# A change to a kernel

A Trainium2 kernel in raw Bass. Each change is traced through the code before it is run; then its result is given, and at the end why.

## The inputs

From the reference program:

~~~python
kernel_name = 'mk_flamingo_gated_d1_seqx_r2_793fd1'
~~~

The reference program's inputs, by name, type and shape:

~~~text
x: float32 [4, 1024, 1024]
ctx_1024: float32 [4, 1024, 512]
g_xattn: float32 [1]
g_ffn: float32 [1]
L0_xattn_in_proj_w: float32 [1024, 512]
L0_xattn_conv_w: float32 [1024, 4]
L0_xattn_conv_b: float32 [1024]
L0_xattn_x_proj_w: float32 [64, 1024]
L0_xattn_dt_proj_w: float32 [1024, 32]
L0_xattn_dt_proj_b: float32 [1024]
L0_xattn_A_log: float32 [1024, 16]
L0_xattn_D: float32 [1024]
L0_ffn_gate_w: float32 [32, 1024]
L0_ffn_gate_bias: float32 [32]
L0_ffn_w1: float32 [32, 1024, 512]
L0_ffn_w2: float32 [32, 512, 1024]
L0_ffn_w3: float32 [32, 1024, 512]
L0_ffn_shared_gate: float32 [1024, 1024]
L0_ffn_shared_up: float32 [1024, 1024]
L0_ffn_shared_down: float32 [1024, 1024]
~~~

## The kernel

This version passes the check below. Parts that the changes do not touch are left out, as marked.

~~~python
from contextlib import ExitStack
import concourse.bass as bass
from concourse import mybir
P = 128
B, L, DM = 4, 1024, 512
DI, NST, DR, DC = 1024, 16, 32, 4
H, F, FS = 1024, 512, 1024
NE, TOPK, NG, TG = 32, 4, 4, 2
CAP = 2 * (2 * 512 * TOPK // NE)
NT = B * L
SCALE, EPS = 2.0, 1e-5
ET = DI // P
KD = DM // P
KH = H // P
TT = NT // P
ST = NE * CAP // P
TPE = CAP // P
HB = 512
NEWTON = 3
ROOT = 3 + 3 * NEWTON
CHOICE = 21
ROUTE = CHOICE + 5
DROPPED = 1 << 16
TB = 32
NC = L // TB
GN = 4
NH = NST // 2
# ... lines 28 to 33 stand in the diff
F32R = mybir.dt.float32r
I32 = mybir.dt.int32
U32 = mybir.dt.uint32
AX = mybir.AxisListType.X
def after(eng, sem, value):
    if isinstance(value, int):
        if value > 0:
            eng.wait_ge(sem, value)
    else:
        assert value.min_val > 0
        eng.wait_ge(sem, value)
def turns(eng, n, body, last=False, first=1):
    for i in range(first):
        body(i)
    with eng.Fori(first, n - last) as i:
# ... lines 49 to 54 stand in the diff
        ctx.callback(self.give_back)
    def give_back(self):
        self.nc.clear_and_free_semaphores(self)
        self.nc.all_engine_barrier()
    def __call__(self, name):
        self.append(self.nc.alloc_semaphore(name))
        return self[-1]
class Steps:
    def __init__(self, eng, sem, per):
        self.eng, self.sem, self.per, self.n, self.turn = eng, sem, per, 0, 0
    def start(self, turn):
        self.turn, self.n = turn, 0
    def resume(self, turn, n):
        self.turn, self.n = turn, n
    def end(self):
        assert self.n == self.per, (self.n, self.per)
    def then(self, ins, gate=None):
        ins.then_inc(self.sem, 1)
        self.n += 1
        self.eng.wait_ge(self.sem, self.turn * self.per + self.n)
        if gate is not None:
            self.eng.sem_inc(gate, 1)
def inverse_root(st, dve, y, var, tmp):
    st.then(dve.tensor_scalar(tmp[:, 0:1], var, EPS, None, ALU.add))
    st.then(dve.tensor_scalar(tmp[:, 1:2].bitcast(I32), tmp[:, 0:1].bitcast(I32), 1, None, ALU.arith_shift_right))
    st.then(dve.tensor_scalar(y.bitcast(I32), tmp[:, 1:2].bitcast(I32), -1.0, float(0x5F3759DF), ALU.mult, ALU.add))
    for _ in range(NEWTON):
        st.then(dve.scalar_tensor_tensor(out=tmp[:, 1:2], in0=y, scalar=y, in1=tmp[:, 0:1], op0=ALU.mult, op1=ALU.mult))
        st.then(dve.tensor_scalar(tmp[:, 1:2], tmp[:, 1:2], -0.5, 1.5, ALU.mult, ALU.add))
        st.then(dve.tensor_tensor(y, y, tmp[:, 1:2], ALU.mult))
def inverse_roots(st, dve, y, var, tmp):
    st.then(dve.tensor_scalar(tmp[:, 0, :], var, EPS, None, ALU.add))
    st.then(dve.tensor_scalar(tmp[:, 1, :].bitcast(I32), tmp[:, 0, :].bitcast(I32), 1, None, ALU.arith_shift_right))
    st.then(dve.tensor_scalar(y.bitcast(I32), tmp[:, 1, :].bitcast(I32), -1.0, float(0x5F3759DF), ALU.mult, ALU.add))
    for _ in range(NEWTON):
        st.then(dve.tensor_tensor(tmp[:, 1, :], y, y, ALU.mult))
        st.then(dve.tensor_tensor(tmp[:, 1, :], tmp[:, 1, :], tmp[:, 0, :], ALU.mult))
        st.then(dve.tensor_scalar(tmp[:, 1, :], tmp[:, 1, :], -0.5, 1.5, ALU.mult, ALU.add))
# ... lines 93 to 99 stand in the diff
        USILU, XP, DT, LOG, DUT = 1, 1, ET + 1, ET + 3, ET + 5
        def z_steps(g):
            if g < ET:
                a = 1 + 3 * (g // 2) + g % 2
                return (a, a), (a + 1, a + 1)
            a = 13 + (g - ET) * 5 // 2
            if a + 3 >= Q:
                return (a, a), (a + 1, a + 1)
            if a + 3 >= Q - 1:
                return (a, a), (a + 1, a + 2)
            return (a, a + 1), (a + 2, a + 3)
        counted = {ZG * g + i: (z_steps(g)[0][i], z_steps(g)[1][i]) for g in range(Q // ZG) for i in range(ZG)}
        z_counted = [[k for k in range(Q) if counted[k][0] == s] for s in range(Q)]
        z_gated = [[k for k in range(Q) if counted[k][1] == s] for s in range(Q)]
        assert sum(map(len, z_gated)) == Q
        w_in = arena[:, 0:KD * DI].rearrange("p (k e) -> p k e", k=KD)
        w_x = sb("w_x", [P, ET, 3, XR])
        w_dts = sb("w_dt_split", [P, DI], F32R)
        conv_w = sb("conv_w", [P, ET, DC])
        conv_b = sb("conv_b", [P, ET])
        dt_b = sb("dt_b", [P, ET])
        a_neg = sb("a_neg", [P, ET, NST + 1])
        ctxT = arena[:, KD * DI:3 * KD * DI].rearrange("p (b k l) -> p b k l", b=2, k=KD)
        u = sb("u", [P, UR, L])
        xd = sb("xd", [XR, L])
        xds = sb("xd_split", [P, L], F32R)
        ebuf = sb("ebuf", [P, SR, L])
# ... lines 127 to 133 left out
        zero = sb("zero1", [P, ROW])
# ... lines 135 to 138 left out
        psX = [ctx.enter_context(nc.psum_tensor(f"psX{i}", [P, L], F32)) for i in range(2)]
        psV = ctx.enter_context(nc.psum_tensor("psV", [P, L], F32))
        psD = ctx.enter_context(nc.psum_tensor("psD", [P, HB], F32))
        psN = ctx.enter_context(nc.psum_tensor("psN", [P, HB], F32))
# ... lines 143 to 169 left out
        s_dust = [[sem(f"p1_du_stored{i}_{place}") for place in range(2)] for i in range(2)]
# ... lines 171 to 195 left out
        block = ctx.enter_context(nc.Block())
# ... lines 197 to 205 left out
        def u_at(q, start=0, size=L):
            return u[:, q % UR, start:start + size]
# ... lines 208 to 227 left out
        def _(sp):
# ... lines 229 to 254 left out
            def store_b(b, part, twin):
# ... lines 256 to 259 left out
                for k in range(P // TB):
                    band = dr["bT"][b, part]
                    diagonal = bass.AP(band.tensor, band.offset + twin * BAND * ROW + k * ET * NH,
                                       [[SKEW, TB], [TB * SKEW, 2], [1, ET * NH]])
                    sp.dma_start(diagonal, f32(bT[k::P // TB, part]).rearrange("t h j n -> t h (j n)")).then_inc(s_btst, 16)
# ... lines 265 to 270 left out
            def store_du(q):
                for part, ready in ((0, s_duhi), (1, s_dulo)):
                    sp.wait_ge(ready, q + 1)
                    sp.dma_start(dr["duT"][q, part].rearrange("t (k j) e -> (t k) j e", j=ET), f32(duT[du_place(q)][:, part]))\
                        .then_inc(s_dust[part][du_place(q)] if q < Q - 1 else early["du_last"], 16)
            def clear_b(b):
                sp.wait_ge(s_zero, 1)
                bands = dr["bT"][b].rearrange("c h z -> (c h z)").rearrange("(p r z) -> p r z", p=P, z=ROW)
                sp.dma_start(bands, zero[:].unsqueeze(1).to_broadcast([P, bands.shape[1], ROW])).then_inc(s_btz, 16)
            def zero_matrix(piece):
                sp.wait_ge(s_psx, (B - 1) * ET)
                sp.wait_ge(s_zero, 1)
                rows = f32(m0[:]).rearrange("p (r z) -> p r z", z=ROW)[:, TB // 2 + 4 * piece:TB // 2 + 4 * piece + 4]
                sp.dma_start(rows, zero[:].unsqueeze(1).to_broadcast([P, 4, ROW])).then_inc(s_mz, 16)
            def first_matrix():
                sp.wait_ge(s_mz, 16 * 4)
                sp.wait_ge(s_mzp, 1)
                sp.wait_ge(s_btst, 4 * P // TB * 16)
                for dst_, src_ in matrix_blocks(f32(m0[:]).rearrange("p (t r) -> p t r", t=TB), dr, 0, 0):
                    sp.dma_start(dst_, src_).then_inc(early["m"], 16)
            def first_du(part):
# ... lines 292 to 294 left out
                for twin in range(2):
                    sp.dma_start(f32(taps[part * 2 * TB + twin:(part + 1) * 2 * TB:2]), dr["duT"][0, twin]).then_inc(early["du"], 16)
# ... lines 297 to 347 left out
            sp.wait_ge(s_btst, 4 * P // TB * 16 * B)
# ... lines 349 to 352 left out
            for stored in s_dust:
                for place in range(2):
                    sp.wait_ge(stored[place], 16 * sum(du_place(q) == place for q in range(Q - 1)))
# ... lines 356 to 463 left out
        def _(act):
# ... lines 465 to 478 left out
            def b_head(b):
# ... lines 480 to 483 left out
                after(act, s_btst, b * 4 * P // TB * 16)
# ... lines 485 to 580 left out
        def _(dve):
# ... lines 582 to 632 left out
            def du_rest(q):
                dve.wait_ge(s_duhi, q + 1)
                after(dve, s_dust[1][du_place(q)], du_before(q) * 16)
                place = duT[du_place(q)]
                dve.tensor_tensor(place[:, 1], du_bank(q), f32(place[:, 0]), ALU.subtract).then_inc(s_dulo, 1)
# ... lines 638 to 650 left out
            def b_rest(b):
                dve.wait_ge(s_bthi, b + 1)
                after(dve, s_btst, b * 4 * P // TB * 16)
# ... lines 654 to 685 left out
            du_rest(DRAINED)
            correction(LAST - 2)
            du_rest(DRAINED + 1)
            correction(LAST - 1)
            delta(LAST - 2)
            delta(LAST - 1)
            for q in range(LAST, Q):
                correction(q)
                delta(q)
                du_rest(q - LAG)
                if q == LAST + 1:
                    b_rest(B - 1)
            for q in range(Q - LAG, Q):
                du_rest(q)
        @block.gpsimd
        def _(pool):
            def step(s):
                on_tile(s, LOG, lambda q: delta_and_du(pool, q) if q < TAIL else None)
            steps(step)
            pool.wait_ge(s_psx, Q)
            pool.memset(f32(m0[:, 0:TB * ROW // 2]), 0.0).then_inc(s_mzp, 1)
def matrix_blocks(m, dr, b, half):
    for part in range(2):
        for a in range(TB // BAND):
            band = dr["bT"][b, part, half]
            rows = bass.AP(band.tensor, band.offset + a * BAND * SKEW, [[BAND * ROW, 2 * BAND], [1, BAND * ROW]])
            p0 = part * 2 * TB + a * 2 * BAND
# ... lines 713 to 719 stand in the diff
        PARTS = 4
        CP = NC // PARTS
        CH = CP // 2
        HR = 4
        AHEAD, BEHIND = 3, 6
# ... lines 725 to 733 stand in the diff
        dl = sb("dl", [P, 2, L])
        dbu = sb("dbu", [P, 2, GN, L])
        h = sb("h", [P, HR, L])
        aux = sb("aux", [P, ET, P])
        da = [ctx.enter_context(nc.psum_tensor(f"da{i}", [P, L], F32)) for i in range(2)]
        psb = ctx.enter_context(nc.psum_tensor("psb", [P, CP, TB, GN], F32))
        psy = ctx.enter_context(nc.psum_tensor("psy", [P, ET, P], F32))
        ut = aux[:].rearrange("p t c -> p (t c)")
        def product_bank(k):
            if k < GN and k % 2:
                return psy[:].rearrange("p e (q n) -> p (e q) n", n=GN).rearrange("p (c t) n -> p c t n", t=TB)
            return psb[:]
        s_c = sem("p2_constants")
        s_gate = sem("p2_gate")
        s_zero = sem("p2_matrix_zero")
        s_m = [sem(f"p2_matrix_loaded{half}") for half in range(2)]
        s_du = [sem(f"p2_du_loaded{r}") for r in range(PARTS)]
        s_cl = [sem(f"p2_c_loaded{n}") for n in range(NST)]
        s_ld = [sem(f"p2_delta_loaded{i}") for i in range(2)]
        s_ut = sem("p2_u_loaded")
        s_szl = sem("p2_silu_loaded")
        s_gst = sem("p2_gated_stored")
        s_mm = sem("p2_input_multiplied")
        s_ev = sem("p2_input_copied")
        s_da = sem("p2_decay")
        s_scan = sem("p2_state")
        s_hc = sem("p2_state_times_c")
# ... lines 761 to 763 left out
        s_gated = sem("p2_gated")
        block = ctx.enter_context(nc.Block())
# ... lines 766 to 771 left out
        def _(sp):
# ... lines 773 to 776 left out
            def load_du(i, r):
                after(sp, s_mm, 2 * ((i - 1) * NST + NST - PARTS + r + 1) if i else 0)
                for part in range(2):
                    for twin in range(2):
                        sp.dma_start(f32(duT[part * 2 * TB + twin:(part + 1) * 2 * TB:2, r * CP:(r + 1) * CP, :]),
                                     dr["duT"][i, twin][:, r * CP:(r + 1) * CP, :]).then_inc(s_du[r], 16)
            def load_m(b, half):
                if b:
                    sp.wait_ge(s_mm, 2 * ((b * ET - 1) * NST + (half + 1) * NH))
                else:
                    sp.wait_ge(s_zero, 1)
                for dst_, src_ in matrix_blocks(f32((m0, m1)[half]).rearrange("p (t r) -> p t r", t=TB), dr, b, half):
                    sp.dma_start(dst_, src_).then_inc(s_m[half], 16)
# ... lines 790 to 792 left out
            def load_u(i):
                if i == 0:
                    sp.wait_ge(early["du_last"], 32)
# ... lines 796 to 800 left out
            def store(i):
                sp.wait_ge(s_gated, i + 1)
                sp.dma_start(dr["gated"][i // ET].rearrange("(t p) (e c) -> e p t c", p=P, c=P)[i % ET], aux[:])\
                    .then_inc(s_gst if i < NU - 1 else early["gated"], 16)
            def first_weights():
                sp.wait_ge(s_mm, 2 * ((NU - 1) * NST + NH))
                for mat, src_ in enumerate((io["w_sg"], io["w_su"])):
                    for half in range(2):
                        w0 = (2 * mat + half) * KH * HB // 2
                        sp.dma_start(arena[:, w0:w0 + KH * HB // 2].rearrange("p (k f) -> p k f", k=KH // 2),
                                     src_[:, 0:HB].rearrange("(h k p) f -> h p k f", h=2, p=P)[half]).then_inc(early["w3"][mat][half], 16)
            def first_tokens():
                sp.wait_ge(s_mm, 2 * SETS)
                sp.wait_ge(s_gst, 16 * ET)
                for t in range(2):
                    for i, src_ in enumerate((dr["gated"], io["x"])):
                        w0 = 2 * KH * HB + (2 * i + t) * H
                        sp.dma_start(arena[:, w0:w0 + H], src_.rearrange("b (t p) h -> (b t) p h", p=P)[t]).then_inc(early["x"][t], 16)
            load_delta(0)
            for n in range(FIRST):
                load_c(0, n)
            load_u(0)
            load_m(0, 1)
            for n in range(FIRST, NST):
                load_c(0, n)
            for i in range(NU):
                b = (i + 1) // ET
                turn = i % ET == ET - 1 and b < B
                turned = i % ET == 0 and i
                final = i == NU - 1
# ... lines 831 to 839 stand in the diff
                    load_u(i)
                if turned:
                    for n in range(12, NST):
# ... lines 843 to 849 stand in the diff
                        load_du(i + 1, r)
                load_silu(i)
                if final:
# ... lines 853 to 859 stand in the diff
        def _(act):
            act.dma_start(gate[:], io["g_x"].partition_broadcast(P)).then_inc(s_c, 16)
            def copy_input(k):
                if k >= SETS:
                    return
                g, r = k // GN, k % GN
                after(act, s_scan, (g - 1) * GN)
                for half in range(2):
                    act.wait_ge(s_mm, 2 * k + half + 1)
                    c0 = r * CP + half * CH
                    act.activation(dbu[:, g % 2].rearrange("p n (t c) -> p n t c", c=NC)[:, :, :, c0:c0 + CH],
                                   product_bank(k)[:, half * CH:(half + 1) * CH].rearrange("p c t n -> p n t c"),
                                   ACT.Copy).then_inc(s_ev, 1)
            def unit(i, n, k):
                if n == 0:
                    act.wait_ge(s_ld[i % 2], (i // 2) * 32 + 32)
                after(act, s_scan, k - 1)
                act.activation(da[k % 2][:, :], dl[:, i % 2, :], ACT.Exp, scale=ad[:, i % 2, n:n + 1]).then_inc(s_da, 1)
                copy_input(k + AHEAD)
                if k == GATED_AT:
                    act.wait_ge(s_c, 16)
                    act.activation(gate[:], gate[:], ACT.Tanh).then_inc(s_gate, 1)
                if n == 2:
                    after(act, s_skip, i)
                    act.activation(skip[:], ident[:], ACT.Copy, scale=ad[:, i % 2, NST:NST + 1]).then_inc(s_sk, 1)
            for k in range(AHEAD):
                copy_input(k)
            units(unit)
        @block.vector
        def _(dve):
# ... lines 890 to 904 left out
            dve.wait_ge(early["du_last"], 32)
# ... lines 906 to 908 left out
        def _(pool):
            pool.memset(f32(m1), 0.0).then_inc(s_zero, 1)
# ... lines 911 to 917 left out
        def _(pe):
            def multiply_b(k):
                i, g, r = k // NST, (k % NST) // GN, k % GN
                if g == 0:
                    if i:
                        pe.wait_ge(s_du[r], i * 64)
                    elif r == 0:
                        pe.wait_ge(early["du"], 64)
                half = k % (ET * NST) // NH
                if k == 0:
                    pe.wait_ge(early["m"], 2 * TB // BAND * 16)
                elif k % (ET * NST) in (0, NH):
                    pe.wait_ge(s_m[half], (i // ET + half) * 2 * TB // BAND * 16)
                for half in range(2):
                    after(pe, s_ev, 2 * ((k - 1 if k <= GN else k) - 1) + half + 1)
                    for j in range(half * CH, (half + 1) * CH):
                        mm = pe.matmul(product_bank(k)[:, j], duT[:, r * CP + j, :], m[g // 2][:, :, r * CP + j, g % 2 * GN:(g % 2 + 1) * GN], start=True, stop=True)
                    mm.then_inc(s_mm, 1)
            def add_state(k):
                i, n = k // NST, k % NST
                if n == 0:
                    after(pe, s_gated, i)
                pe.wait_ge(s_hc, k + 1)
                for t in range(ET):
                    mm = pe.matmul(psy[:, t, :], h[:, k % HR, t * P:(t + 1) * P], ident[:], is_transpose=True,
                                   start=(n == 0 and t % 4 == 0), stop=(n == NST - 1 and t % 4 == 3))
                mm.then_inc(s_ys, 1)
                if n == SKIPPED:
                    pe.wait_ge(s_sk, i + 1)
                    pe.wait_ge(s_ut, i * 16 + 16)
                if 0 <= n - SKIPPED < ET // 2:
                    for t in (2 * (n - SKIPPED), 2 * (n - SKIPPED) + 1):
                        mm = pe.matmul(psy[:, t, :], ut[:, t * P:(t + 1) * P], skip[:], start=False, stop=False)
                    if n == SKIPPED + ET // 2 - 1:
                        mm.then_inc(s_skip, 1)
            for k in range(SETS + BEHIND):
                if k < SETS:
                    multiply_b(k)
                if k >= BEHIND:
                    add_state(k - BEHIND)
def shared_pass(nc, io, dr, part, slots, weights, ids, xg, ident, arena, early, wsp=None, xT=None, out=None):
# ... lines 959 to 965 stand in the diff
        EG = NE // NG
# ... lines 967 to 981 stand in the diff
            psX = ps("psXT", [P, 2, 4, P])
            xt = rest[:, 0:2 * H].rearrange("p (r h) -> p r h", r=2)
            xn = sb("xn", [P, 2, H])
            psR = ps("psR", [P, HB])
            tri = sb("tri", [P, P])
            ones = sb("ones", [P, P])
            iota = sb("iota", [P, NE])
            lower = sb("lower", [P, NG, NG])
            bias = sb("bias", [P, NE])
            gw = sb("gw", [P, KH, NE])
            gate2 = sb("gate_scaled", [P, 1])
            tok = sb("tok", [P, 2], I32)
            step = sb("token_step", [P, 1], I32)
            zero = sb("zero_table", [P, NE * CAP // P], I32)
            stats, mv, root, rstd = sb("stats", [P, 12]), sb("mv", [P, 2]), sb("root", [P, 2]), sb("rstd", [P, 1])
            th, scores, sc = sb("th", [P, NE]), sb("scores", [P, NE]), sb("sc", [P, NG, EG])
            gm, gs = sb("gm", [P, NG, 8]), sb("gs", [P, NG])
            gt, eq, rank = sb("gt", [P, NG, NG]), sb("eq", [P, NG, NG]), sb("rank", [P, NG])
            m8, i8, idx = sb("m8", [P, 8]), sb("i8", [P, 8], U32), sb("idx", [P, TOPK])
            oh, ow = sb("oh", [P, TOPK, NE]), sb("ow", [P, TOPK, NE])
            mask, run = sb("mask", [P, NE]), sb("run", [P, NE])
            w4, ws = sb("w4", [P, TOPK]), sb("ws", [P, 2])
            pos, over, sf = sb("pos", [P, TOPK]), sb("over", [P, TOPK]), sb("sf", [P, TOPK])
            si = sb("si", [P, 2, TOPK], I32)
            xTf = sb("xTf", [P, 2, KH, P])
            xin = rest[:, 2 * H:4 * H].rearrange("p (r h) -> p r h", r=2)
        else:
            y = raw.rearrange("p r (k h) -> p r k h", h=H)
            si = sb("si", [P, 2, TOPK], I32)
# ... lines 1011 to 1027 left out
        if route:
# ... lines 1029 to 1037 left out
            gated = dr["gated"].rearrange("b (t p) h -> (b t) p h", p=P)
# ... lines 1039 to 1043 left out
        block = ctx.enter_context(nc.Block())
# ... lines 1045 to 1054 left out
        def _(sp):
# ... lines 1056 to 1063 left out
            if route:
                sp.wait_ge(early["gated"], 16)
            def load(t, par):
                if route:
                    sp.dma_start(xt[:, par, :], gated[t]).then_inc(s_x[par], 16)
                    sp.dma_start(xin[:, par, :], x0[t]).then_inc(s_x[par], 16)
                else:
                    sp.dma_start(xT[:, par].bitcast(F32), dr["xT"][t]).then_inc(s_x[par], 16)
            def store_transposed(t, par):
                sp.wait_ge(s_xlo, 2 * t + 2)
                sp.dma_start(dr["xT"][t], xT[:, par].bitcast(F32)).then_inc(s_xtst[par], 16)
# ... lines 1075 to 1077 left out
            def store(t, par):
                sp.wait_ge(*((s_ac, t + 1) if route else (s_sum, t * SUMS + SUMS)))
                sp.dma_start(dr["acc"][t] if route else o[t], ac[:, par, :])\
                    .then_inc(early["acc"] if route and isinstance(t, int) and t == TT - 1 else s_acst[par], 16)
            cols = slice(0, HB)
            if route:
                for half in range(2):
                    sp.wait_ge(s_wlo, half + 1)
                    sp.dma_start(raw[:, 0, halves[half]].rearrange("p (k f) -> p k f", k=KF // 2),
# ... lines 1087 to 1090 left out
            def first_expert():
                sp.wait_ge(s_wlo, 6)
                for m, src in enumerate((io["w1"], io["w3"])):
                    for half in range(2):
                        sp.dma_start(raw[:, m, halves[half]].rearrange("p (k f) -> p k f", k=KH // 2),
                                     src[0].rearrange("(h k p) f -> h p k f", h=2, p=P)[half]).then_inc(early["w4"][m][half], 16)
# ... lines 1097 to 1122 left out
            def first_ids():
# ... lines 1124 to 1126 left out
                for r in range(2 * TPE):
                    sp.dma_start(ids[:, r:r + 1], tab[r]).then_inc(early["ids"][r], 16)
# ... lines 1129 to 1135 left out
        if route:
            @block.gpsimd
            def _(pool):
                def add_x(j, par):
                    if isinstance(j, int) and j == 0:
                        pool.wait_ge(early["x"][par], 32)
# ... lines 1142 to 1170 left out
                for t in range(TPE):
                    pool.wait_ge(early["ids"][t], 16)
                    pool.sem_inc(s_carry, 1)
                    pool.indirect_dma_start(xg[:, t, :], None, dr["xn"],
                                            bass.IndirectOffsetOnAxis(ap=ids[:, t:t + 1], axis=0),
                                            bounds_check=NT - 1, oob_is_err=False).then_inc(early["gat"][t], 16)
        else:
            @block.gpsimd
            def _(pool):
                pool.memset(y, 0.0).then_inc(s_zero, 1)
                pool.wait_ge(s_zero, 1)
                pool.wait_ge(early["ob"], 16)
# ... lines 1183 to 1195 left out
        def _(pe):
            def x_transpose(t, par):
                pe.wait_ge(s_xn, t + 1)
                after(pe, s_xlo, 2 * t)
                for k in range(KH):
# ... lines 1201 to 1209 left out
            def up(dst, m, par, done):
                product(dst[:], [[xT[:, par, c, k, :] for c in range(2)] for k in range(KH)],
                        [[wsp[:, m, c, k * HB:(k + 1) * HB] for c in range(2)] for k in range(KH)], done)
            def down(t):
                pe.wait_ge(s_hlo, t + 1)
                after(pe, s_ac if route else s_half, t)
                for hb in range(H // HB):
                    product(psO[:, hb * HB:(hb + 1) * HB], [[hT[:, c, k, :] for c in range(2)] for k in range(KF)],
                            [[wsp[:, 2, c, k * H + hb * HB:k * H + (hb + 1) * HB] for c in range(2)] for k in range(KF)],
                            s_d if hb else None)
            def logits(t, par):
                for k in range(KH):
                    mm = pe.matmul(psR[:, 0:NE], xTf[:, par, k, :], gw[:, k, :], start=(k == 0), stop=(k == KH - 1))
# ... lines 1223 to 1229 left out
            def pair(j):
                for par in range(2):
# ... lines 1232 to 1235 left out
                    else:
                        if known and t == 0:
                            pe.wait_ge(early["xT"], 16)
# ... lines 1239 to 1265 left out
            def h_transpose(t):
                pe.wait_ge(s_h, t + 1)
                after(pe, s_hlo, t)
                for k in range(KF):
# ... lines 1270 to 1277 left out
        def _(act):
# ... lines 1279 to 1282 left out
            def weight_head(m):
                for half in range(2):
                    act.wait_ge(early["w3"][m][half] if m < 2 else s_raw[half], 16)
                    act.activation(wsp[:, m, 0, halves[half]], raw[:, m % 2, halves[half]], ACT.Copy).then_inc(s_whi, 1)
            def x_head(t, par, j):
# ... lines 1288 to 1290 left out
                for hb in range(2):
                    ks = slice(4 * hb, 4 * hb + 4)
                    act.activation(xT[:, par, 0, ks, :], psX[:, hb], ACT.Copy).then_inc(s_xhi, 1)
# ... lines 1294 to 1301 left out
                    if not first:
                        h_head(t - 1)
                    act.wait_ge(s_g, t + 1)
                    after(act, s_htr, t)
                    act.activation(sg[:], psG[:], ACT.Silu).then_inc(s_sg, 1)
                    if route and not last:
                        x_head(t + 1, 1 - par, j + par)
                        logit_tanh(t + 1, False)
                    if route and last:
                        expert_head(0)
            def logit_tanh(t, first):
                act.wait_ge(s_lg, t + 1)
                if not first:
                    act.wait_ge(s_ch, (t - 1) * ROUTE + 1)
                    act.wait_ge(s_posr, t)
                act.activation(th[:], psR[:, 0:NE], ACT.Tanh, scale=0.5).then_inc(s_th, 1)
            def expert_head(m):
                act.wait_ge((s_g, s_u)[m], TT)
                for half in range(2):
                    act.wait_ge(early["w4"][m][half], 16)
                    act.activation(wsp[:, m, 0, halves[half]], raw[:, m, halves[half]], ACT.Copy).then_inc(s_whi, 1)
            def h_head(t):
                act.wait_ge(s_htr, t + 1)
                after(act, s_d, t)
                act.activation(hT[:, 0], psH[:], ACT.Copy).then_inc(s_hhi, 1)
            def scaled_out(t, j, par):
                act.wait_ge(s_d, t + 1)
                after(act, s_acst[par], j * 16)
                act.activation(ac[:, par, :], psO[:], ACT.Copy, scale=gate[:, 0:1]).then_inc(s_ac, 1)
            if route:
                weight_head(0)
                x_head(0, 0, 0)
                weight_head(1)
                gate_tanh()
                weight_head(2)
            else:
                act.wait_ge(early["ob"], 16)
                gate_tanh()
            turns(act, TT // 2, pair, last=True, first=2)
            if route:
                scaled_out(TT - 2, TT // 2 - 1, 0)
            h_head(TT - 1)
            if route:
                expert_head(1)
                scaled_out(TT - 1, TT // 2 - 1, 1)
        @block.vector
        def _(dve):
            f32 = lambda ap: ap.bitcast(F32)
            def x_rest(t, par):
                for hb in range(2):
                    ks = slice(4 * hb, 4 * hb + 4)
                    dve.wait_ge(s_xhi, 4 * t + 2 * (hb + 1))
                    dve.tensor_tensor(xT[:, par, 1, ks, :], psX[:, hb], f32(xT[:, par, 0, ks, :]), ALU.subtract)\
                        .then_inc(s_xlo, 1)
            def h_rest(t):
                dve.wait_ge(s_hhi, t + 1)
                dve.tensor_tensor(hT[:, 1], psH[:], f32(hT[:, 0]), ALU.subtract).then_inc(s_hlo, 1)
            def multiply(t):
                dve.wait_ge(s_sg, t + 1)
                dve.wait_ge(s_u, t + 1)
                dve.tensor_tensor(sg[:], sg[:], psU[:], ALU.mult).then_inc(s_h, 1)
# ... lines 1363 to 1470 left out
                    dve.wait_ge(s_whi, 2 * m + half + 1)
                    dve.tensor_tensor(wsp[:, m, 1, halves[half]], raw[:, m % 2, halves[half]],
                                      f32(wsp[:, m, 0, halves[half]]), ALU.subtract).then_inc(s_wlo, 1)
            def expert_rest(m):
                for half in range(2):
                    dve.wait_ge(s_whi, 2 * (3 + m) + half + 1)
                    dve.tensor_tensor(wsp[:, m, 1, halves[half]], raw[:, m, halves[half]],
                                      f32(wsp[:, m, 0, halves[half]]), ALU.subtract).then_inc(s_wlo, 1)
            if route:
                norm(0, 0, 0)
                weight_rest(0)
                x_rest(0, 0)
                weight_rest(1)
                dve.wait_ge(s_c, 16 * NCONST)
                dve.wait_ge(s_init, 1)
                dve.wait_ge(s_tanh, 1)
                dve.tensor_scalar(gate2[:], gate[:], SCALE, None, ALU.mult)
                weight_rest(2)
            turns(dve, TT // 2, pair, last=True, first=2)
            if route:
                expert_rest(0)
            else:
                finish(TT - 2, TT // 2 - 1, 0)
            h_rest(TT - 1)
            if route:
                expert_rest(1)
            else:
# ... lines 1498 to 1512 stand in the diff
        psO = [ps(f"psO4{t}", [P, HB]) for t in range(2)]
        psT = [ps(f"psT4{t}", [P, 4, P]) for t in range(2)]
        s_raw = [[sem(f"p4_matrix_loaded{i}_half{half}") for half in range(2)] for i in range(2)]
        s_ids = [sem(f"p4_ids_loaded{i}") for i in range(IR)]
        s_gat = [sem(f"p4_rows_gathered{i}") for i in range(TPE)]
        s_obst = [sem(f"p4_rows_stored{i}") for i in range(TPE)]
        s_whi = sem("p4_matrix_heads")
        s_wlo = sem("p4_matrix_rests")
        s_tr = sem("p4_transposed")
        s_thi = sem("p4_transposed_heads")
        s_tlo = sem("p4_transposed_rests")
        s_g = sem("p4_gate_product")
        s_u = sem("p4_up_product")
        s_sg = sem("p4_silu")
        s_h = sem("p4_hidden")
        s_d = sem("p4_down_product")
        s_oa = sem("p4_out_first_half")
        s_ob = sem("p4_out_second_half")
        s_carry = sem("p4_pool_carry")
        block = ctx.enter_context(nc.Block())
        f32 = lambda ap: ap.bitcast(F32)
        ROUNDS = [("h", 0, 0), ("x", 0, 0), ("h", 1, 0), ("x", 0, 1), ("x", 1, 0), ("x", 1, 1)]
        H_DONE = (1, 3)
        X_DONE = (4, 6)
        halves = (slice(0, WN // 2), slice(WN // 2, WN))
        NR = len(ROUNDS)
        HEAD = 2 * TPE
# ... lines 1540 to 1544 left out
        def gathered(eng, e, t):
            if isinstance(e, int) and e == 0:
                eng.wait_ge(early["gat"][t], 16)
# ... lines 1548 to 1555 left out
        def _(sp):
            tab = dr["tab"].rearrange("(s p) o -> s p o", p=P)
            def load_ids(s, r):
                sp.dma_start(ids[:, r:r + 1], tab[s]).then_inc(s_ids[r], 16)
            def load_matrix(e, x, m):
# ... lines 1561 to 1566 left out
                for half in range(2):
                    after(sp, s_wlo, 2 * (3 * e + m - 2) + half + 1 - DONE)
                    sp.dma_start(raw[:, c, halves[half]].rearrange("p (k f) -> p k f", k=(KF if m == 2 else KH) // 2),
                                 src[half]).then_inc(s_raw[c][half], 16)
            def store_rows(e, t):
                sp.wait_ge(s_oa, TPE * e + t + 1)
                sp.wait_ge(s_ob, TPE * e + t + 1)
                sp.dma_start(dr["ob"].rearrange("(s p) h -> s p h", p=P)[TPE * e + t], ob[:, t, :])\
                    .then_inc(early["ob"] if t and isinstance(e, int) and e == NE - 1 else s_obst[t], 16)
            load_matrix(0, 0, 2)
            load_matrix(1, 1, 0)
            def expert(e, j, x):
# ... lines 1579 to 1581 left out
                if not (known and e + 2 >= NE):
                    for t in range(TPE):
                        gathered(sp, e, t)
                        load_ids(TPE * (e + 2) + t, (TPE * x + t) % IR)
# ... lines 1586 to 1589 left out
                if known and e == NE - 1:
                    sp.wait_ge(s_u, TPE * NE)
                    sp.dma_start(xT[:, 0].bitcast(F32), dr["xT"][0]).then_inc(early["xT"], 16)
# ... lines 1593 to 1598 left out
        def _(pool):
            def expert(e, j, x):
                if isinstance(e, int) and e == 0:
                    return
                for t in range(TPE):
                    if isinstance(e, int) and e < 2:
                        pool.wait_ge(early["ids"][(TPE * x + t) % IR], 16)
                        pool.wait_ge(s_tr, 2 * t + 2)
                    else:
                        pool.wait_ge(s_ids[(TPE * x + t) % IR], (e // 2) * 16)
                        pool.wait_ge(s_tr, HEAD + (e - 2) * NR + X_DONE[t])
                    pool.sem_inc(s_carry, 1)
                    r = (TPE * x + t) % IR
                    pool.indirect_dma_start(xg[:, t, :], None, dr["xn"],
                                            bass.IndirectOffsetOnAxis(ap=ids[:, r:r + 1], axis=0),
# ... lines 1614 to 1616 left out
        def _(pe):
            def transpose_round(kind, t, hb, n, bank, e):
                if kind == "h":
                    pe.wait_ge(s_h, TPE * e + t + 1)
# ... lines 1621 to 1641 left out
            def gate_up(e, x, m, t, ks=range(KH)):
                if ks[0] == 0:
                    after(pe, (s_sg, s_h)[m], TPE * (e - 1) + t + 1 if not (isinstance(e, int) and e == 0) else 0)
                product((psG, psU)[m][t][:], [[xT[:, t, part, k, :] for part in range(2)] for k in range(KH)],
                        [weights_of(x, m, k, 0) for k in range(KH)], (s_g, s_u)[m], ks,
                        2 * (3 * e + m) - DONE if t == 0 and not (isinstance(e, int) and e == 0) else None)
            def down(e, x, t, hb):
                after(pe, (s_oa, s_ob)[hb], TPE * e + t)
                product(psO[hb][:], [[hT[:, t, part, k, :] for part in range(2)] for k in range(KF)],
                        [weights_of(x, 2, k, hb * HB) for k in range(KF)], s_d, range(KF),
                        2 * (3 * e + 2) - DONE if t == 0 and hb == 0 else None)
            def expert(e, j, x):
# ... lines 1654 to 1658 left out
                for t in range(TPE):
# ... lines 1660 to 1662 left out
                gate_up(e, x, 1, 1, range(KH // 2))
                round_of("h", 0, 0)
                gate_up(e, x, 1, 1, range(KH // 2, KH))
# ... lines 1666 to 1679 left out
        def split(e, step, *which):
            for kind, t, hb, n, bank in rounds(e):
                if (kind, t, hb) == which:
                    step(kind, t, n, bank, hT[:, t] if kind == "h" else xT[:, t, :, 4 * hb:4 * hb + 4, :], e)
        @block.scalar
        def _(act):
            def head(kind, t, n, bank, dst, e):
# ... lines 1687 to 1689 left out
                elif e is not None:
                    act.wait_ge(s_u, TPE * e + t + 1)
                act.activation(dst[:, 0], psT[bank][:], ACT.Copy).then_inc(s_thi, 1)
            def matrix_head(e, x, m):
# ... lines 1694 to 1696 left out
                else:
                    after(act, (s_g, s_u)[m - 1], TPE * e if not (isinstance(e, int) and e < 1) else 0)
# ... lines 1699 to 1705 left out
            def silu(e, t):
                act.wait_ge(s_g, TPE * e + t + 1)
# ... lines 1708 to 1727 left out
            act.wait_ge(early["acc"], 16)
            for n in range(HEAD):
                head("x", n // 2, n, n % 2, xT[:, n // 2, :, 4 * (n % 2):4 * (n % 2) + 4, :], None)
            turns(act, NE // XT, four(expert), last=True)
        @block.vector
        def _(dve):
# ... lines 1734 to 1741 left out
            def multiply(e, t):
                dve.wait_ge(s_sg, TPE * e + t + 1)
                dve.wait_ge(s_u, TPE * e + t + 1)
# ... lines 1745 to 1770 left out
            for n in range(HEAD):
                rest("x", n // 2, n, n % 2, xT[:, n // 2, :, 4 * (n % 2):4 * (n % 2) + 4, :], None)
            turns(dve, NE // XT, four(expert), last=True)
def program(nc, io, out):
    assert FS == 2 * HB
    dt = lambda name, shape, t=F32: nc.dram_tensor(name, shape, t, kind="Internal").ap()
    dr = {k: dt("scratch_" + k, s) for k, s in dict(
        a=(ET, P, NST + 1), x1=(TT, P, H), gated=(B, L, H), u=(B * ET, P, L), dl=(B * ET, P, L), szT=(B * ET, P, ET, P),
        c=(B, NST, L), xn=(NT, H), acc=(TT, P, H), ob=(NE * CAP, H)).items()}
    dr["duT"] = dt("scratch_duT", (B * ET, 2, TB, NC, P))
    dr["bT"] = dt("scratch_bT", (B, 2, 2, TB * SKEW))
    dr["xT"] = dt("scratch_xT", (TT, P, 2, KH, P))
    dr["tab"] = dt("scratch_tab", (NE * CAP, 1), I32)
    WN = KH * HB
    with ExitStack() as ctx:
        sem = Semaphores(nc, ctx)
        ident = ctx.enter_context(nc.sbuf_tensor("ident", [P, P], F32))
        with nc.sbuf_tensor("m_first", [P, TB * ROW], F32R) as m0, nc.sbuf_tensor("du_taps", [P, NC, P], F32R) as taps:
            pass
        with nc.sbuf_tensor("raw_place", [P, 2 * WN], F32), nc.sbuf_tensor("xT_place", [P, 2, 2, KH, P], F32R) as xT:
            pass
        arena = ctx.enter_context(nc.sbuf_tensor("arena", [P, 2 * WN + 4 * H], F32))[:]
        early = dict(m=sem("early_matrix"), du=sem("early_du"), x=[sem(f"early_tokens{i}") for i in range(2)],
                     w3=[[sem(f"early_shared{i}_half{half}") for half in range(2)] for i in range(2)],
                     w4=[[sem(f"early_expert{i}_half{half}") for half in range(2)] for i in range(2)], xT=sem("early_transposed"),
                     ids=[sem(f"early_ids{i}") for i in range(2 * TPE)], gat=[sem(f"early_rows{i}") for i in range(TPE)],
                     du_last=sem("last_du_stored"), gated=sem("last_gated_stored"), acc=sem("last_acc_stored"),
                     ob=sem("last_rows_stored"))
        mamba_inputs(nc, io, dr, ident, arena, m0, taps, early)
# ... lines 1800 to 1806 stand in the diff
        fourth = ctx.enter_context(nc.sbuf_tensor("wsp_fourth", [P, 2, WN], F32R))
        experts(nc, io, dr, ids, xg, ident, arena, early, [wsp[:, 0], wsp[:, 1], wsp[:, 2], fourth[:]], xT)
        shared_pass(nc, io, dr, 1, slots, weights, ids, xg, ident, arena, early, wsp, xT, out)
def kernel(x, ctx_1024, g_xattn, g_ffn, L0_xattn_in_proj_w, L0_xattn_conv_w, L0_xattn_conv_b, L0_xattn_x_proj_w,
           L0_xattn_dt_proj_w, L0_xattn_dt_proj_b, L0_xattn_A_log, L0_xattn_D, L0_ffn_gate_w, L0_ffn_gate_bias,
           L0_ffn_w1, L0_ffn_w2, L0_ffn_w3, L0_ffn_shared_gate, L0_ffn_shared_up, L0_ffn_shared_down):
    import numpy as np
    import concourse.bacc as bacc
    from concourse.bass_utils import run_bass_kernel_spmd
    per_tile = lambda v: np.ascontiguousarray(np.asarray(v).reshape(-1, P).T)
    t = lambda v: np.ascontiguousarray(np.asarray(v).T)
    arrays = dict(
        x=np.asarray(x), ctxT=np.ascontiguousarray(np.asarray(ctx_1024).transpose(0, 2, 1)),
        w_in=t(L0_xattn_in_proj_w), w_x=t(L0_xattn_x_proj_w), w_dt=t(L0_xattn_dt_proj_w),
        conv_w=np.asarray(L0_xattn_conv_w), conv_b=per_tile(L0_xattn_conv_b), dt_b=per_tile(L0_xattn_dt_proj_b),
        a_log_d=np.concatenate([np.asarray(L0_xattn_A_log), np.asarray(L0_xattn_D)[:, None]], 1), g_x=np.asarray(g_xattn), g_f=np.asarray(g_ffn),
        ident=np.eye(P, dtype=np.float32), tri=np.triu(np.ones((P, P), np.float32), 1),
        iota=np.arange(NE, dtype=np.float32), lower=np.tril(np.ones((NG, NG), np.float32), -1).reshape(-1),
        tok=(np.arange(P)[:, None] + P * np.arange(2)[None, :]).astype(np.int32), gate_w=t(L0_ffn_gate_w),
        gate_b=np.asarray(L0_ffn_gate_bias), w1=np.asarray(L0_ffn_w1), w2=np.asarray(L0_ffn_w2), w3=np.asarray(L0_ffn_w3),
        w_sg=np.asarray(L0_ffn_shared_gate), w_su=np.asarray(L0_ffn_shared_up), w_sd=np.asarray(L0_ffn_shared_down))
    nc = bacc.Bacc("TRN2", target_bir_lowering=False, num_devices=1)
    io = {k: nc.dram_tensor("in_" + k, a.shape, mybir.dt.from_np(a.dtype), kind="ExternalInput").ap()
          for k, a in arrays.items()}
    out = nc.dram_tensor("out", (B, L, H), F32, kind="ExternalOutput").ap()
    program(nc, io, out)
    r = run_bass_kernel_spmd(nc, [{"in_" + k: a for k, a in arrays.items()}], core_ids=[0])
    return r.results[0]["out"]
~~~

## The check

Each version is built for the chip and then run in the instruction-level simulator with its race detector on. The run must end, and the outputs must be finite and agree with the reference within bounds. A version can fail by a data race, a semaphore race, a deadlock, NaN or inf, wrong values, a read of memory that it has not written, or a refusal by the build. The simulator fills memory that was never written with NaN and refuses most reads of bytes that still belong to an earlier tile.

## Change 1, to the kernel above

~~~diff
--- before.py
+++ after.py
@@ -28,6 +28,7 @@
 BAND = 8
 ROW = NC * NH
 SKEW = 2 * BAND * ROW + ROW
+LINE = 64
 ALU = mybir.AluOpType
 ACT = mybir.ActivationFunctionType
 F32 = mybir.dt.float32
@@ -49,6 +50,16 @@
         body(i)
     if last:
         body(n - 1)
+def places(nc, ctx, named=lambda name: name):
+    def place(name, shape, dt=F32):
+        size = 4
+        for n in shape[1:]:
+            size *= n
+        tensor = ctx.enter_context(nc.sbuf_tensor(named(name), shape, dt))
+        if -(-size * 2 // LINE) % 2:
+            ctx.enter_context(nc.sbuf_tensor(named(name + "_pad"), [P, LINE // 8], F32))
+        return tensor
+    return place
 class Semaphores(list):
     def __init__(self, nc, ctx):
         self.nc = nc
@@ -93,7 +104,7 @@
         st.then(dve.tensor_tensor(y, y, tmp[:, 1, :], ALU.mult))
 def mamba_inputs(nc, io, dr, ident, arena, m0, taps, early):
     with ExitStack() as ctx:
-        sb = lambda name, shape, dt=F32: ctx.enter_context(nc.sbuf_tensor(name, shape, dt))
+        sb = places(nc, ctx)
         sem = Semaphores(nc, ctx)
         Q, SR, ZG, ZR, UR = B * ET, 4, 2, 4, 15
         XR = DR + 2 * NST
@@ -713,7 +724,7 @@
             yield m[p0:p0 + 2 * BAND, a * BAND:(a + 1) * BAND].rearrange("p t r -> p (t r)"), rows
 def selective_scan(nc, io, dr, ident, arena, m0, duT, early):
     with ExitStack() as ctx:
-        sb = lambda name, shape, dt=F32: ctx.enter_context(nc.sbuf_tensor(name, shape, dt))
+        sb = places(nc, ctx)
         sem = Semaphores(nc, ctx)
         NU = B * ET
         SETS = NU * NST
@@ -725,9 +736,9 @@
         GATED, SKIPPED = 1, 6
         GATED_AT = 8
         FIRST = 5
+        m0, m1 = m0[:], sb("m", [P, TB * ROW], F32R)[:]
         skip = sb("skip", [P, P])
         gate = sb("gate2", [P, 1])
-        m0, m1 = m0[:], sb("m", [P, TB * ROW], F32R)[:]
         m = [v.rearrange("p (t c n) -> p t c n", t=TB, c=NC) for v in (m0, m1)]
         c = sb("c", [P, NST, L])
         ad = sb("ad", [P, 2, NST + 1])
@@ -831,9 +842,7 @@
                 if not final:
                     load_delta(i + 1)
                 if turned:
-                    load_m(b, 1)
-                if turned:
-                    for n in range(8, 12):
+                    for n in range(10, 12):
                         load_c(b, n)
                 if i:
                     store(i - 1)
@@ -843,7 +852,7 @@
                         load_c(b, n)
                 if turn:
                     load_m(b, 0)
-                    for n in range(2):
+                    for n in range(4):
                         load_c(b, n)
                 for r in range(PARTS):
                     if not final:
@@ -853,7 +862,8 @@
                     first_weights()
                     first_tokens()
                 if turn:
-                    for n in range(2, 8):
+                    load_m(b, 1)
+                    for n in range(4, 10):
                         load_c(b, n)
             store(NU - 1)
         @block.scalar
@@ -959,7 +969,7 @@
     route = part == 0
     with ExitStack() as ctx:
         nm = lambda name: f"{name}_s{part}"
-        sb = lambda name, shape, dt=F32: ctx.enter_context(nc.sbuf_tensor(nm(name), shape, dt))
+        sb = places(nc, ctx, nm)
         ps = lambda name, shape: ctx.enter_context(nc.psum_tensor(nm(name), shape, F32))
         named = Semaphores(nc, ctx)
         sem = lambda name: named(nm(name))
@@ -967,15 +977,15 @@
         KF = HB // P
         WN = KH * HB
         raw = arena[:, 0:2 * WN].rearrange("p (r w) -> p r w", r=2)
+        if route:
+            xT = sb("xT", [P, 2, 2, KH, P], F32R)
+        hT = sb("hT", [P, 2, KF, P], F32R)
         gate = sb("gate", [P, 1])
         rest = arena[:, 2 * WN:2 * WN + 4 * H]
-        if route:
-            xT = sb("xT", [P, 2, 2, KH, P], F32R)
         ac = sb("ac", [P, 2, H])
         if not route:
             x1t = xg
         sg = sb("sg", [P, HB])
-        hT = sb("hT", [P, 2, KF, P], F32R)
         psG, psU = ps("psG", [P, HB]), ps("psU", [P, HB])
         psO, psH = ps("psO", [P, H]), ps("psH", [P, KF, P])
         if route:
@@ -1498,15 +1508,15 @@
                 finish(TT - 1, TT // 2 - 1, 1)
 def experts(nc, io, dr, ids, xg, ident, arena, early, wsp, xT):
     with ExitStack() as ctx:
-        sb = lambda name, shape, dt=F32: ctx.enter_context(nc.sbuf_tensor(name, shape, dt))
+        sb = places(nc, ctx)
         ps = lambda name, shape: ctx.enter_context(nc.psum_tensor(name, shape, F32))
         sem = Semaphores(nc, ctx)
         KF = F // P
         WN = KH * F
         IR, WR, XT = 4, 4, 4
         raw = arena[:, 0:2 * WN].rearrange("p (r w) -> p r w", r=2)
+        hT = sb("hT4", [P, TPE, 2, KF, P], F32R)
         sg = sb("sg4", [P, TPE, F])
-        hT = sb("hT4", [P, TPE, 2, KF, P], F32R)
         ob = sb("ob", [P, TPE, H])
         psG = [ps(f"psG4{t}", [P, F]) for t in range(TPE)]
         psU = [ps(f"psU4{t}", [P, F]) for t in range(TPE)]
@@ -1800,7 +1810,7 @@
         selective_scan(nc, io, dr, ident, arena, m0, taps, early)
         slots = ctx.enter_context(nc.sbuf_tensor("slots", [P, TT * TOPK], I32))
         weights = ctx.enter_context(nc.sbuf_tensor("weights", [P, TT * TOPK], F32))
-        ids = ctx.enter_context(nc.sbuf_tensor("ids", [P, 2 * TPE], I32))
+        ids = ctx.enter_context(nc.sbuf_tensor("ids", [P, 2 * P], I32))
         xg = ctx.enter_context(nc.sbuf_tensor("xg", [P, TPE, H], F32))
         wsp = ctx.enter_context(nc.sbuf_tensor("wsp", [P, 3, 2, WN], F32R))
         shared_pass(nc, io, dr, 0, slots, weights, ids, xg, ident, arena, early, wsp)
~~~

### Trace

1. The hunks in diff order.
- `LINE = 64` and `places`: each `sb` call may be followed by a 32-byte `_pad` tensor.
- `mamba_inputs`, `selective_scan`, `shared_pass` and `experts` take `sb` from `places`.
- `selective_scan`: `m1` is allocated before `skip` and `gate`.
- SP loop: `load_m(b, 1)` moves from the turned trip to the end of the turn trip. `load_c` groups 0-1, 2-7, 8-11, 12-15 become 0-3, 4-9, 10-11, 12-15.
- `shared_pass`: `xT` and `hT` are allocated before `gate`.
- `experts`: `hT4` comes before `sg4`.
- `program`: `ids` grows from 4 to 256 columns.

2. `places` arithmetic. `-(-size * 2 // LINE) % 2` parses as ceil(size / 32), then modulo 2. For `gate2`, size is 4, the ceiling is 1, so a pad of `[P, 8]` F32 (32 bytes) follows. For `ad`, 2*17*4 = 136 gives 5, so a pad follows. For `skip`, 512 gives 16 and no pad. Could the lambda's callers break? The calls pass name, shape and optionally dtype, as `place` accepts. `named` is the identity or `nm`, so the two shared passes get distinct pad names. `size = 4` matches F32, F32R, I32 and U32. Tensors enter the same `ctx`, so release stays in stack order. Nobody reads a pad, so its unwritten bytes reach no output.

3. Does an allocation order carry an alias? `m0`, `taps` and `xT_place` are made in `program` and released before `arena`. `m0` is 32*256*4 = 32768 bytes and `taps` 32*128*4 = 16384. `raw_place` is 32768 and `xT_place` 16384. `arena` is 12288*4 = 49152, exactly over both pairs. None of these goes through `places`, and all precede the changed allocations. Transfers that cross a phase land in `arena`, `m0`, `taps`, `xT_place`, `ids` or `xg`, all placed in `program`. Reordering local tensors moves none of them within a phase. `m0, m1 = m0[:], sb(...)` stays ahead of the `m = [...]` line. `hT` uses `KF`, set just above; part 1 still takes its `xT` argument. Closed.

4. Space in `experts`, in bytes: `ident` 512, `arena` 49152, `slots` 512, `weights` 512, `ids` 1024, `xg` 2*1024*4 = 8192, `wsp` 98304, `wsp_fourth` 32768. That is 190976. Adding `hT4` 8192, `sg4` 4096 and `ob` 8192 gives 211456. The Trainium skill's SBUF page leaves 224 minus 16 KiB, or about 208 KiB. The margin is about 1,400.

5. Space in the routing pass. The program part without `fourth` is 158208. `xT` 16384, `hT` 4096, `ac` 8192, `sg` 2048, `xn` 8192 and `xTf` 8192 bring 205312. The tensors that get no pad are `tri` 512, `ones` 512, `iota` 128, `lower` 64, `bias` 128, `gw` 1024, `zero` 256, `stats` 48 (64 as rounded), `th`, `scores`, `sc`, `gm` 512 together, `gt` and `eq` 128, `oh` and `ow` 1024, `mask` and `run` 256. That is 4608. Eighteen small ones at 64 with their pads (`gate`, `gate2`, `tok`, `step`, `mv`, `root`, `rstd`, `gs`, `rank`, `m8`, `i8`, `idx`, `w4`, `ws`, `pos`, `over`, `sf`, `si`) add 1152. Total 211072, margin about 1,800. Lines 1011 to 1027 are left out; the printed tensors fit.

6. Space in `selective_scan`: 49664 + `m` 32768 + `skip` 512 + `gate2` 64 + `c` 65536 + `ad` 192 + `dl` 8192 + `dbu` 32768 + `h` 16384 + `aux` 4096 = 210176. It fits with about 2,700 spare. In `mamba_inputs`, the visible pads are for `conv_b` (32 bytes), `dt_b` (32) and `a_neg` (544, ceiling 17): 96 bytes. Lines 127 to 133 and 135 to 138 are left out, so no total can be formed; the growth is small. Part 1 of `shared_pass` has 190976 plus 4096, 64, 8192, 2048 and 64 = 205440, far below the limit in what is printed.

7. `load_m(b, 1)` at its new place: can it overwrite `m1` under the PE? For b = 1 it is issued at i = 7 and waits `s_mm` for 2*((8 - 1)*16 + 16) = 256. `multiply_b` adds 2 per k, so 256 means k = 0..127 are complete. The reads of `m1` for batch 0 end with k = 127 (n = 15, `g // 2` = 1). The increment sits on the last matmul of each half, and the skill's TensorE page says matmuls complete in program order. The next `m1` read is k = 136, which waits `s_m[1]` for (1 + 1)*128 = 256. `matrix_blocks` yields 2*4 = 8 transfers of 16, so the first load gives 128 and this one 256. For b = 3, issued at i = 23, the wait is 768, and the read waits 4*128 = 512. Batch b - 1 was fully awaited by the PE before its own `s_mm` increments, so no increments of two batches mix. Closed.

8. Does the earlier place deadlock SP? At i = 7 the last `load_du(8, 3)` waits 2*(7*16 + 16 - 4 + 3 + 1) = 256, the same value. The new wait is met as soon as that one is. What must happen for k = 127: the PE has done `add_state` up to 120. `add_state` at n = 0 needs `s_gated` 7, for unit 6, whose silu load was issued at i = 6. At n = 6 it needs `s_ut`, from `load_u(7)`, issued earlier in trip 7. `load_delta(7)` was issued in trip 6. Nothing needed is behind the wait.

9. `load_c` groups: do 0-3, 4-9, 10-11, 12-15 cover all sixteen exactly once? Yes, so the per-n semaphores `s_cl[n]` still count one load per batch. The body of `load_c` is left out. Its slot n was last used by unit i = 7 at k = 112 + n, so a slot-release wait needs k up to 115 for n = 2, 3 and up to 121 for n = 8, 9. Before n = 2, 3 in SP order stands `load_m(1, 0)`, which waits 2*(112 + 8) = 240, i.e. products through k = 119. Could waiting for k = 115 in front of `load_du(8, 0)` form a cycle? `load_du(8, 0)` feeds k = 128 onwards, and uses of `c` at k = 115 need only products below that. No cycle. Slots 8 and 9 need k = 121, and `load_m(b, 1)` has already seen products of k = 127. Remaining uses depend on states and decays of unit 7, whose inputs are loaded. Closed.

10. After the move, is anything of unit 8 late? Trip 8 starts with `load_delta(9)`, then `load_c` 10 and 11, then `store(7)`, which waits `s_gated` 8. The `c` slots 0-11 and both matrices are issued by then, more than before. Slots 12-15 still follow the store as earlier. Gating unit 7 needs its states and its silu, whose loads were all issued by the end of trip 7.

11. `ids` at `[P, 256]`: users index `ids[:, r:r + 1]` with r below 4. `tab[r]` fills the column and `early["ids"][r]` is awaited before the gather. Only the row pitch grows. Each access stays `[P, 1]`, partitions from dim 0. Columns 4 to 255 are never read by the printed code. Closed.

12. Weighing: no printed line gives a fault. The riskiest new access is the earlier write of `m1`, closed by `sp.wait_ge(s_mm, 2 * ((b * ET - 1) * NST + (half + 1) * NH))`. The residual risk is space or a `load_c` wait in unprinted lines. The forecast is a pass.

Verdict before the run: it passes the check (chance of passing: 90 in 100).

### Result

The version failed with a data race.

~~~text
RaceCondition: Single-core race (core 0)
WRITE(xTf_s0) without proper synchronization with prior op READ(aux) that updates last_gated_stored to 16, but this WRITE only waited on last_gated_stored >= 0. The prior op is SDMA packets on HWDGE queue of SP (qSPDynamicHW) engines 0,1,2,3,4,5,6,7,8,9,10,11,12,13,14,15 (#1081 on engine 0).
Prior Instruction I-5290 :  SP DMACopy wait:S[p2_gated]>=32 out=[dt.float32@scratch_gated_set+3146624:[[1024, 128], [131072, 8], [1, 128]]] in=[dt.float32@aux_set:[[1024, 128], [128, 8], [1, 128]]] queue=qSPDynamicHW mode=Copy oob_is_err=True cce_op=AluOpType.bypass single_packet=False ant_dge_precooked=True  update:S[last_gated_stored]+=16
Current Instruction I-23430 : ACT Activation out=[dt.float32@xTf_s0_set+512:[[2048, 128], [1, 512]]] in=[dt.float32@psXT_s0_set+512:[[1024, 128], [1, 512]], 0, 1, 0] func=ActivationFunctionType.Copy  update:S[x_heads_s0]++1
~~~

## Trying a fix

The message says the last `gated` store, which SP queues in phase two, may still read `aux` when ACT copies the second half of tile 0's transposed values into `xTf_s0`. `store(NU - 1)` leaves its completion to `early["gated"]`; SP waits for it in the routing pass, but ACT reaches `x_head(0, 0, 0)` without such a wait. By the printed sizes `aux` occupies bytes 206080 to 210176. The pads and mainly `ids` at 1024 bytes move `xTf` to 202880, so buffer 0 now ends at 206976; before the change it ended at 205408, below `aux` at 206016. Buffer 1 overlapped already, but likely follows `weight_head(2)`, whose matrix load SP issues after its wait. ACT's first use needs the completion itself. A wait there orders both buffers and keeps the new layout; no other printed routing tensor reaches `aux`.

~~~diff
--- before.py
+++ after.py
@@ -1341,4 +1341,5 @@
             if route:
                 weight_head(0)
+                act.wait_ge(early["gated"], 16)
                 x_head(0, 0, 0)
                 weight_head(1)
~~~

The wait for 16 covers the whole last store before either `xTf` buffer is written. SP queued that store in the previous phase, so nothing it needs stands behind ACT, and a second waiter does not consume the count. No byte moves. The last `acc` and `ob` stores keep their printed guards or lie apart from the new tensors. The remaining risk is a later overlap or a missing wait in unprinted lines; a pass is likely. Chance of passing: 88 in 100.

The patched version passed the check.

The run confirms that ACT's wait closes the reported race and that no further fault shows in the check; the patched version was not run on a chip. The patch cures the fault and keeps all of the change. It gives up the overlap of the last `gated` store with `x_head(0, 0, 0)`. SP could instead wait after `store(NU - 1)`, before the phase's closing barrier. The role of `weight_head(2)` rests on left-out lines.

## Why change 1 failed

The deciding rule is on the DMA page of the Trainium skill: only the full completion increment shows that a DMA has finished. A barrier between engines alone does not give ACT that order, and neither does SP's wait in the routing pass, since ACT waits for nothing behind it before `x_head(0, 0, 0)`. Before the change, separate addresses protected the first buffer, not a wait. A chip could store overwritten `aux` values; `weight_head(0)` delays ACT but orders nothing (not run).

The trace in hindsight. Step 3 went wrong: "Transfers that cross a phase land in `arena`, `m0`, `taps`, `xT_place`, `ids` or `xg`". It looked only at destinations. The line `.then_inc(s_gst if i < NU - 1 else early["gated"], 16)` shows a read of a local tensor still open at the phase's end.

Steps 5 and 6 held the numbers. Step 5 ends `xTf` at 211072, and 8192 less is its start. Step 6 ends `aux` at 210176, and 4096 less is its start. They were used only against the space limit and not against each other.

Step 11's "Only the row pitch grows" was also false: `ids` grew from 16 bytes (32 as rounded) to 1024 and pushed every later tensor up by 992, and the pads before `xTf` added 576 more. The sums themselves stand. Step 10's "more than before" was false as well, though it had no part in the failure: the old order had also issued slots 0 to 11 and both matrices before `store(7)`. Step 12's "no printed line gives a fault", its choice of the `m1` write as the riskiest new access and its limit of the residual risk to space or a `load_c` wait were false too.

To carry over. When a change resizes, pads or reorders SBUF tensors, list the DMAs whose completion is not waited for before their phase ends, sources included. Then compute which later tensors cover those bytes. Check that each write over a source, and each access to a destination, is ordered after that DMA's read or write, for instance by the engine's own wait for the full completion or by a barrier or semaphore that follows another engine's wait for it.
